# A change to a kernel

A Trainium2 kernel in raw Bass. Each change is traced through the code before it is run; then its result is given, and at the end why.

## The inputs

The reference program's inputs, by name, type and shape:

~~~text
x: float32 [8, 512, 256]
ctx_768: float32 [8, 64, 192]
L0_xattn_ln1_w: float32 [256]
L0_xattn_ln1_b: float32 [256]
L0_xattn_ln2_w: float32 [192]
L0_xattn_ln2_b: float32 [192]
L0_xattn_ln3_w: float32 [256]
L0_xattn_ln3_b: float32 [256]
L0_xattn_Wq: float32 [256, 256]
L0_xattn_Wkv: float32 [192, 512]
L0_xattn_Wproj: float32 [256, 256]
L0_xattn_bproj: float32 [256]
L0_xattn_W1: float32 [256, 1024]
L0_xattn_b1: float32 [1024]
L0_xattn_W2: float32 [1024, 256]
L0_xattn_b2: float32 [256]
L1_xattn_Wq1: float32 [256, 1024]
L1_xattn_Wk1: float32 [256, 1024]
L1_xattn_Wv1: float32 [256, 1024]
L1_xattn_Wo1: float32 [1024, 256]
L1_xattn_bo1: float32 [256]
L1_xattn_Wq2: float32 [256, 1024]
L1_xattn_Wk2: float32 [192, 1024]
L1_xattn_Wv2: float32 [192, 1024]
L1_xattn_Wo2: float32 [1024, 256]
L1_xattn_bo2: float32 [256]
L1_xattn_Wp: float32 [256, 2048]
L1_xattn_bp: float32 [2048]
L1_xattn_Wf: float32 [1024, 256]
L1_xattn_bf: float32 [256]
L1_xattn_g1: float32 [256]
L1_xattn_b1: float32 [256]
L1_xattn_g2: float32 [256]
L1_xattn_b2: float32 [256]
L1_xattn_g3: float32 [256]
L1_xattn_b3: float32 [256]
~~~

## The kernel

This version passes the check below. Parts that the changes do not touch are left out, as marked.

~~~python
import numpy as np
import concourse.bass as bass
# ... lines 3 to 8 stand in the diff
AX = mybir.AxisListType
NB, NT, C, CC, NK, FF = 8, 512, 256, 192, 64, 1024
EPS = 1e-5
P_LN1W, P_LN1B, P_LN2W, P_LN2B, P_LN3W, P_LN3B = 0, 2, 4, 6, 8, 10
P_G1, P_B1, P_G2, P_B2, P_G3, P_B3 = 12, 14, 16, 18, 20, 22
# ... lines 14 to 29 left out
class Line:
    def __init__(self, eng, sem):
        self.eng, self.sem, self.count, self.items, self.seen = eng, sem, 0, [], {}
    def wait(self, *marks):
        for m in marks:
            if m is None:
                continue
            sem, n = m
            if self.seen.get(sem.name, 0) >= n:
                continue
            self.seen[sem.name] = n
            self.items.append((0, self.eng.wait_ge, (sem, n), {}))
    def quiet(self, f, *a, **k):
        self.items.append((0, f, a, k))
    def do(self, f, *a, **k):
        self.items.append((1, f, a, k))
        self.count += 1
        return (self.sem, self.count)
    def last(self):
        return (self.sem, self.count)
# ... lines 50 to 54 left out
class Port:
    def __init__(self, sem):
        self.sem, self.count = sem, 0
    def start(self, line, out, in_):
        line.items.append((16, line.eng.dma_start, (out, in_), {}))
        line.items[-1] = (0, start_dma, (line.eng, out, in_, self.sem), {})
        self.count += 16
        return (self.sem, self.count)
def start_dma(eng, out, in_, sem):
    eng.dma_start(out, in_).then_inc(sem, 16)
def build(nc, x, ctx_in, par, con, bias, wts, out):
    es = ExitStack()
    with es:
        R = es.enter_context(nc.sbuf_tensor("R", [128, NR], FR))
        F = es.enter_context(nc.sbuf_tensor("F", [128, NF], FP))
        PS = es.enter_context(nc.psum_tensor("PS", [128, 4096], FP))
        xs = nc.dram_tensor("xs", [NB, NT, C], FP, kind="Internal").ap()
        sd = nc.dram_tensor("sd", [4, 4096], FP, kind="Internal").ap()
        def sem(n):
            return es.enter_context(nc.semaphore(n))
        pe = Line(nc.tensor, sem("pe_done"))
        act = Line(nc.scalar, sem("act_done"))
        dve = Line(nc.vector, sem("dve_done"))
        pool = Line(nc.gpsimd, sem("pool_done"))
        sp = Line(nc.sync, sem("sp_done"))
        lines = [pe, act, dve, pool, sp]
        pt_x = [Port(sem(f"x_in{i}")) for i in range(4)]
        pt_o = [Port(sem(f"x_out{i}")) for i in range(4)]
        pt_w = [Port(sem(f"w_in{i}")) for i in range(16)]
        pt_c = Port(sem("const_in"))
# ... lines 85 to 89 left out
        def shaped(a, off, dims):
            n = int(np.prod(dims))
            v = a[:, off:off + n]
            names = "abcd"[:len(dims)]
            if len(dims) > 1:
                v = v.rearrange("p (" + " ".join(names) + ") -> p " + " ".join(names),
                                **dict(zip(names, dims)))
            return v
        class Area:
            def __init__(self, a, size, base=0):
                self.a, self.size, self.at, self.base = a, size, base, base
            def take(self, *dims):
                off = self.at
                self.at += int(np.prod(dims))
                assert self.at <= self.size, (self.at, self.size)
                return shaped(self.a, off, dims)
        ra, fa = Area(R, NR), Area(F, NF)
        def pair(*dims):
            return ra.take(*dims), ra.take(*dims)
        def f32(ap):
            return ap.bitcast(FP)
        def bank(i, n=1):
            return PS[:, 512 * i:512 * (i + n)]
        free = [[] for _ in range(8)]
        def barrier():
            marks = [ln.last() for ln in (pe, act, dve, pool)] + [(p.sem, p.count) for p in ports if p.count]
            for ln in lines:
                ln.wait(*marks)
# ... lines 118 to 120 left out
        def one(o, l, r, start, stop, mark=False, share=False):
            f = pe.do if mark else pe.quiet
# ... lines 123 to 127 left out
        def rnd(line, o, i):
            if line is act:
                return act.do(nc.scalar.activation, o, i, ACT.Identity)
            if line is dve:
                return dve.do(nc.vector.tensor_copy, o, i)
            return pool.do(nc.gpsimd.tensor_scalar, o, i, 1.0, 1.0, ALU.mult, ALU.mult)
        def rest(line, o, i, hi):
            return line.do(line.eng.tensor_tensor, o, i, f32(hi), ALU.subtract)
        ident = fa.take(128)
        prm = fa.take(NPAR)
        ve = fa.take(4)
        rstd = fa.take(4)
        mhalf = fa.take(4)
        stt = fa.take(4, 6)
        mv = fa.take(4, 2)
        X = [fa.take(4, C) for _ in range(2)]
        brow = fa.take(C)
# ... lines 145 to 150 stand in the diff
        def view(t, b):
            return t[b].rearrange("(p q) c -> p q c", p=128)
# ... lines 153 to 168 stand in the diff
            for q in range(4):
                m = dve.do(nc.vector.bn_aggr, mv[:, q, :], stt[:, q, :])
            dve.wait(m)
            m = dve.do(nc.vector.tensor_scalar, ve, mv[:, :, 1], EPS, None, ALU.add)
# ... lines 173 to 175 left out
            for q in range(4):
                m = dve.do(nc.vector.tensor_scalar, xt[:, q, 0:n], src[:, q, 0:n], mv[:, q, 0:1],
                           rstd[:, q:q + 1], ALU.subtract, ALU.mult)
            return m
# ... lines 180 to 187 stand in the diff
                for q in range(4):
                    f = pe.do if q == 3 else pe.quiet
                    m = f(nc.tensor.transpose, bank(b0 + k)[:, 128 * q:128 * q + 128],
                          xt[:, q, 128 * k:128 * k + 128], ident)
            act.wait(m)
            for k in range(2):
                ln["b"] = act.do(nc.scalar.activation, xf[:, k, :], bank(b0 + k), ACT.Identity,
                                 scale=prm[:, wcol + k:wcol + k + 1], bias=prm[:, bcol + k:bcol + k + 1])
                free[b0 + k] = [ln["b"]]
        def ln_c(b):
            nh, nl = ns[b % 2]
# ... lines 199 to 235 stand in the diff
            if last:
                store_x(b, dst, x_ready[b])
                x_free[b % len(X)] = x_ready[b]
            return m
        def o_half(W, wk, slots, ready, b, half, bk):
            pe.wait(*free[bk], *ready)
            for q in (2 * half, 2 * half + 1):
                o = bank(bk)[:, 256 * (q % 2):256 * (q % 2) + 256]
                for i, (oh, ol) in enumerate(slots):
                    m = mm3(o, (oh[:, 128 * q:128 * q + 128], ol[:, 128 * q:128 * q + 128]),
                            (W[0][:, wk + i, :], W[1][:, wk + i, :]), i == 0, i == 1, mark=(i == 1))
            xv = X[b % len(X)][:, 2 * half:2 * half + 2, :]
            dve.wait(m, x_ready[b])
            x_ready[b] = dve.do(nc.vector.tensor_tensor, xv,
                                bank(bk).rearrange("p (a c) -> p a c", a=2), xv, ALU.add)
# ... lines 251 to 260 stand in the diff
            KT = pair(2, NT)
            VF = pair(C)
            stage = fa.take(4 * 512)
            self_ = X[2][:, 0:2, :].rearrange("p a b -> p (a b)").rearrange("p (a b) -> p a b", a=4)
            pst = [stage[:, 1024 * i:1024 * i + 1024] for i in range(2)]
            SQ = [fa.take(32) for _ in range(2)]
            SR = [fa.take(32) for _ in range(2)]
            M = fa.take(4, 128)
            OFs, SF, RS = [fa.take(NT) for _ in range(2)], fa.take(NT), fa.take(NT)
            q_s = [pair(NT) for _ in range(3)]
            k_s = [pair(512) for _ in range(3)]
# ... lines 272 to 277 stand in the diff
            pt_c.start(sp, m2f, con[:, K_M2:K_M2 + 256].rearrange("p (a b) -> p a b", a=4))
            m = pt_c.start(sp, self_, con[:, K_S1:K_S1 + 512].rearrange("p (a b) -> p a b", a=4))
# ... lines 280 to 286 stand in the diff
                dve.do(nc.vector.memset, f32(v[1])[:, :, 64:128], 0.0)
            c_ready = rnd(dve, sel, self_)
            z = dve.do(nc.vector.memset, M, 0.0)
            a = stats(cx, CC, cin)
            for k, n in ((0, 128), (1, 64)):
                pe.wait(a)
                for q in range(4):
                    f = pe.do if q == 3 else pe.quiet
                    m = f(nc.tensor.transpose, bank(k)[0:n, 128 * q:128 * q + 128],
                          xt[:, q, 128 * k:128 * k + n], ident)
            act.wait(m)
            for k, n in ((0, 128), (1, 64)):
                m = act.do(nc.scalar.activation, xf[0:n, k, :], bank(k)[0:n, :], ACT.Identity,
                           scale=prm[0:n, P_LN2W + k:P_LN2W + k + 1], bias=prm[0:n, P_LN2B + k:P_LN2B + k + 1])
                dve.wait(m)
                h = rnd(dve, yn[0][0:n, k, :], xf[0:n, k, :])
                dve.wait(h)
                l = rest(dve, yn[1][0:n, k, :], xf[0:n, k, :], yn[0][0:n, k, :])
                dve.wait(l)
                for part in range(2):
# ... lines 307 to 313 stand in the diff
                pe.wait(y, *w["kv"])
                for k, n in ((0, 128), (1, 64)):
                    m = mm3(bank(2 + g), [v[0:n, k, 128 * g:128 * g + 128] for v in Wk],
                            [v[0:n, k, :] for v in yn], k == 0, k == 1, mark=(k == 1))
                act.wait(m)
                h = rnd(act, KT[0][:, g, :], bank(2 + g))
                dve.wait(h)
                kt_ready = rest(dve, KT[1][:, g, :], bank(2 + g), KT[0][:, g, :])
            ln_a(0)
            ln_b(6, P_LN1W, P_LN1B, ln["a"])
            n_ready = {0: ln_c(0)}
            for i in range(6):
                free[i] = [act.last()]
            NU = 2 * NB
            q_rdy, k_rdy, v_rdy, nm_rdy, o_rdy = {}, {}, {}, {}, {}
            s1_done, c_done, d_done = {}, {}, {}
            ex = {"n": 0, "st": [None, None]}
            p_rdy, p_free, pw = {}, {}, {}
            nmr = {"red": None}
            norm = {"of": None, "rs": None, "sq": None}
            vf = {"free": None}
            def A(w_, bk):
                b, g = divmod(w_, 2)
                s = w_ % 3
                pe.wait(n_ready[b], *w["q"], *free[bk])
# ... lines 339 to 343 left out
                act.wait(m, c_done.get(w_ - 3))
# ... lines 345 to 348 left out
            def K(w_):
                b, g = divmod(w_, 2)
                pool.wait(kt_ready, c_ready, c_done.get(w_ - 3))
# ... lines 352 to 356 left out
            def V(b, bk):
                pe.wait(*w["kv"], *free[bk])
# ... lines 359 to 366 left out
            def VM(u):
                pool.wait(vf["rdy"], d_done.get(u - 3))
# ... lines 369 to 383 left out
            def NM(u, bk):
# ... lines 385 to 389 left out
                act.wait(m, c_done.get(u - 1))
# ... lines 391 to 408 left out
            def Ph(t, j, e):
                pool.wait(e, d_done.get((t - 1, j)))
# ... lines 411 to 414 left out
            def D(d, j):
# ... lines 416 to 423 left out
                act.wait(m, norm.get(("m1", d - 1)))
                e1 = act.do(nc.scalar.activation, SF[half, :], bank(bk)[64:128, :], ACT.Identity)
                act.wait(o_rdy.get(d - 2))
                e2 = act.do(nc.scalar.activation, OFs[k][half, :], bank(bk)[0:64, :], ACT.Identity)
                free[bk] = [e2]
                norm["e2", d] = e2
                if j == 1:
                    sp.wait(e1, norm.get(("r", d - 2)))
                    norm["m1", d] = pt_1[k].start(sp, SQ[k], SF[0:128:16, :])
            def N1(d):
                k = d % 2
                dve.wait(norm["m1", d], norm.get(("m2", d - 2)))
                m = dve.do(nc.vector.reciprocal, SR[k], SQ[k])
                norm["r", d] = m
                sp.wait(m)
                norm["m2", d] = m2_ = pt_2[k].start(sp, sd[k].rearrange("(p k) -> p k", k=32), SR[k])
                sp.wait(m2_, norm.get(("mul", d - 1)))
                norm["m3", d] = pt_3[k].start(sp, RS, sd[k].rearrange("(h n) -> h n", h=8).unsqueeze(1)
                                              .to_broadcast([8, 16, NT]))
            def N2(d):
                s, k = d % 4, d % 2
                dve.wait(norm["m3", d], norm["e2", d])
                m = dve.do(nc.vector.tensor_tensor, OFs[k], OFs[k], RS, ALU.mult)
                norm["mul", d] = m
                pool.wait(m, e_done.get(d - 4))
                h = rnd(pool, o_s[s][0], OFs[k])
                pool.wait(h)
# ... lines 451 to 456 stand in the diff
                norm_next = ok(w_) and w_ % 2 == 1 and nb_ < NB
                if ok(t):
                    ex = Cc(t, 0)
# ... lines 460 to 478 left out
                if norm_next:
                    ln_a(nb_)
# ... lines 481 to 491 left out
                if norm_next:
                    ln_b(6, P_LN1W, P_LN1B, ln["a"])
                    n_ready[nb_] = ln_c(nb_)
                if ok(u):
                    VM(u)
                if ok(e) and e % 2 == 1:
                    e_done[e] = e_done[e - 1] = o_proj(Wp, 0, [o_s[(e - 1) % 4], o_s[e % 4]], [o_rdy[e], *w["proj"]],
# ... lines 499 to 517 stand in the diff
            nb = {"n": 0}
            def up(n):
                b, m_ = divmod(n, 8)
                pe.wait(n_ready[b], *w[names[0]])
                bks = []
                for g in range(per):
                    bk = nb["n"] % 4
                    nb["n"] += 1
                    bks.append(bk)
                    c0 = FF * g + 128 * m_
                    pe.wait(*free[bk])
# ... lines 529 to 534 stand in the diff
                if gated:
                    act.wait(m, gfree.get(n - 3))
                    g = act.do(nc.scalar.activation, gf[s], bank(bks[1]), ACT.Gelu,
                               bias=prm[:, P_FBP + 8 + m_:P_FBP + 9 + m_])
                    dve.wait(g, hfree.get(n - 3))
                    h = dve.do(nc.vector.scalar_tensor_tensor, out=hf[s], in0=bank(bks[0]),
                               scalar=prm[:, P_FBP + m_:P_FBP + m_ + 1], in1=gf[s], op0=ALU.add, op1=ALU.mult)
                    gfree[n] = h
                    free[bks[0]], free[bks[1]] = [h], [g]
                else:
                    act.wait(m, hfree.get(n - 3))
                    h = act.do(nc.scalar.activation, hf[s], bank(bks[0]), ACT.Gelu,
                               bias=prm[:, P_FB1 + m_:P_FB1 + m_ + 1])
                    free[bks[0]] = [h]
                pool.wait(h, o_done.get(n - 4))
                hh = rnd(pool, hs[n % 4][0], hf[s])
                dve.wait(hh)
                h_rdy[n] = hfree[n] = rest(dve, hs[n % 4][1], hf[s], hs[n % 4][0])
            def down(n):
# ... lines 554 to 557 left out
                    pe.wait(*free[o0], *free[o0 + 1])
                for q in range(4):
                    o = bank(o0 + q // 2)[:, 256 * (q % 2):256 * (q % 2) + 256]
# ... lines 561 to 567 stand in the diff
                        xv = X[b % len(X)][:, 2 * i:2 * i + 2, :]
                        r = dve.do(nc.vector.tensor_tensor, xv,
                                   bank(o0 + i).rearrange("p (a c) -> p a c", a=2), xv, ALU.add)
                        free[o0 + i] = [r]
                    x_free[b % len(X)] = r
                    store_x(b, dst, r)
            for n in range(N + 2):
                if n < N:
                    up(n)
                    b, m_ = divmod(n, 8)
                    if b + 1 < NB:
                        if m_ == 2:
                            load_x(b + 1, src)
                        if m_ == 4:
                            ln_a(b + 1)
                        if m_ == 6:
                            k = nb["n"] % 4
                            b0 = k if k < 3 else 0
                            ln_b(b0, wcol, bcol, ln["a"])
# ... lines 587 to 595 stand in the diff
            o_s = [pair(NT) for _ in range(2)]
            wk = fa.take(6 * 512)
            pst = [wk[:, 1024 * i:1024 * i + 1024] for i in range(2)]
            OA, OB = wk[:, 2048:2560], wk[:, 2560:3072]
            RS = fa.take(NT)
# ... lines 601 to 609 stand in the diff
                    dve.do(nc.vector.memset, f32(qb[i][h])[low, :], 0.0)
                    k0 = dve.do(nc.vector.memset, f32(kb[i][h])[low, :], 0.0)
            dve.wait(k0)
            for i in range(2):
                for h in range(2):
# ... lines 615 to 623 stand in the diff
            ex = {"n": 0, "st": [None, None]}
            nmr = {"red": None}
            identity = ACT.Identity
            def QK(u, b0, parts):
                b, p = divmod(u, 8)
                i = u % 2
                pe.wait(n_ready[b], *w["q1"], *w["k1"])
                for n in parts:
                    W = (Wq, Wk)[n]
                    pe.wait(*free[b0 + n])
# ... lines 634 to 639 stand in the diff
                            src = bank(b0)[64 * h:64 * h + 64, :]
                            hi = act.do(nc.scalar.activation, qa[i][h][top, :], src, identity)
                            q2 = act.do(nc.scalar.activation, qa[i][h][low, :], src, identity)
                            dve.wait(q2)
                            r = dve.do(nc.vector.tensor_tensor, qb[i][h][top, :], src,
                                       f32(qa[i][h])[top, :], ALU.subtract)
                        q_rdy[u] = [q2, r]
                        free[b0] = [q2, r]
                    else:
                        act.wait(m)
                        for h in range(2):
                            src = bank(b0 + 1)[64 * h:64 * h + 64, :]
                            hi = act.do(nc.scalar.activation, ka[i][h][top, :], src, identity)
                            pool.wait(hi, k0)
                            k2 = rnd(pool, kb[i][h][top, :], f32(ka[i][h])[top, :])
                            dve.wait(hi)
                            r = dve.do(nc.vector.tensor_tensor, ka[i][h][low, :], src,
                                       f32(ka[i][h])[top, :], ALU.subtract)
                        ka_rdy[u], k_rdy[u] = r, [k2, r]
                        free[b0 + 1] = [hi, r]
            def V(u, bk):
# ... lines 661 to 663 left out
                c0 = 128 * p
                pe.wait(n_ready[b], *w["v1"], *free[bk])
                for i in range(2):
                    kt = 2 * half + i
                    o = bank(bk)[:, 256 * i:256 * i + 256]
# ... lines 669 to 674 stand in the diff
                src = bank(bk).rearrange("p (t a e) -> p t a e", t=2, a=2)
                for e in range(2):
                    h = act.do(nc.scalar.activation, v_s[s][0][:, 2 * half:2 * half + 2, :, 128 * e:128 * e + 64],
                               src[:, :, :, 64 * e:64 * e + 64], identity)
                dve.wait(h)
                for e in range(2):
                    r = rest(dve, v_s[s][1][:, 2 * half:2 * half + 2, :, 128 * e:128 * e + 64],
                             src[:, :, :, 64 * e:64 * e + 64],
# ... lines 683 to 685 left out
            def B(u, q, b0):
                i = u % 2
                pe.wait(*q_rdy[u], ka_rdy[u], *free[b0], *free[b0 + 1])
                for h in range(2):
                    m = one(bank(b0 + h), qa[i][h][:, 128 * q:128 * q + 128], ka[i][h], True, True, mark=(h == 1))
                dve.wait(m, nmr["red"], z)
                r = dve.do(nc.vector.tensor_reduce, M[:, q, 0:128:64], bank(b0, 2).rearrange("p (a b) -> p a b", a=2),
                           AX.X, ALU.max)
                free[b0], free[b0 + 1] = [r], [r]
                nmr[q] = r
            def NM(u, bk):
# ... lines 697 to 701 left out
                act.wait(m, c_done.get(u - 2), k0)
# ... lines 703 to 712 left out
            def C2(t, j):
# ... lines 714 to 721 left out
                act.wait(m, ex["st"][n])
# ... lines 723 to 725 left out
            def Pj(t, j, n, e):
                pool.wait(e, p_free.get((t - 1, j)))
                return rnd(pool, P[0][:, j, :], pst[n])
            def Pl(t, j, n, h):
                dve.wait(h)
                l = rest(dve, P[1][:, j, :], pst[n], P[0][:, j, :])
                p_rdy[t, j] = l
                ex["st"][n] = l
            def D(d, j):
# ... lines 735 to 740 left out
                for h in range(2):
                    cs = slice(64 * h, 64 * h + 128)
                    ph, pl = [v[:, j, NT * h:NT * h + NT] for v in P]
                    m = mm3(bank(4 + h), (vh[:, j, i, cs], vl[:, j, i, cs]), (ph, pl), j == 0, j == 3,
                            mark=(h == 1))
# ... lines 746 to 752 stand in the diff
                    act.do(nc.scalar.activation, OA[0:64, :], bank(4)[0:64, :], identity)
                    e2 = act.do(nc.scalar.activation, OA[64:128, :], bank(5)[64:128, :], identity)
                    free[4] = free[5] = [e2]
                    sp.wait(e1, norm.get(("r", d - 2)))
                    pt_1[k].start(sp, SQ[k][0:64, :], OB[64:65, :])
                    norm["m1", d] = pt_1[k].start(sp, SQ[k][64:128, :], OB[0:1, :])
                    norm["e2"] = e2
            def N1(d):
                k = d % 2
                dve.wait(norm["m1", d], norm.get(("m2", d - 2)))
                m = dve.do(nc.vector.reciprocal, SR[k], SQ[k])
                norm["r", d] = m
                sp.wait(m)
                dr = sd[k]
                m2 = pt_2[k].start(sp, dr[0:1024].rearrange("(p k) -> p k", k=8), SR[k])
                norm["m2", d] = m2
                sp.wait(m2, norm.get(("mul", d - 1)))
                for h in range(2):
                    m3 = pt_3[k].start(sp, RS[64 * h:64 * h + 64, :],
                                       dr[512 * h:512 * h + 512].partition_broadcast(64))
                norm["m3", d] = m3
            def N2(d):
                s = d % 2
                pool.wait(norm["m3", d], norm["e2"])
                m = pool.do(nc.gpsimd.tensor_tensor, OA, OA, RS, ALU.mult)
                norm["mul", d] = m
                pool.wait(m, e_done.get(d - 2))
# ... lines 780 to 790 left out
            for s in range(-1, NU + 4):
                t, u, d = s, s + 1, s - 1
                b, p = divmod(max(t, 0), 8)
                for j in range(4):
# ... lines 795 to 800 left out
                    if late:
                        Pl(*late.pop())
# ... lines 803 to 812 left out
                    if ok(t):
                        late.append((t, j, n, Pj(t, j, n, ex_m)))
                    e = s - 2 if j == 3 else s - 3
                    if j % 2 == 1 and 0 <= e < NU and e % 2 == 1:
# ... lines 817 to 819 left out
                    if ok(u) and j in (1, 2):
                        B(u, 2 * j - 2, 2)
                    if ok(d - 1) and j == 0:
# ... lines 823 to 828 stand in the diff
                if t >= 0 and b + 1 < NB:
                    if p == 3:
# ... lines 831 to 839 stand in the diff
            X.append(fa.take(4, C))
            cT = ns[1]
            stage = fa.take(8 * 512)
            pst = [stage[:, 1024 * i:1024 * i + 1024] for i in range(1)]
            OFs = [stage[:, 1024 * i:1024 * i + 1024].rearrange("p (a b) -> p a b", a=2) for i in (1, 2)]
            RS = stage[:, 3072:4096].rearrange("p (a b) -> p a b", a=2)
            SF = fa.take(NT)
            M = fa.take(4, 128)
            one_head = f32(m4)[:, 0, 0:64:32]
            SQ, SR = [fa.take(16) for _ in range(2)], [fa.take(16) for _ in range(2)]
            q_s = [pair(2, NT) for _ in range(2)]
            k_s = [pair(2, 128) for _ in range(3)]
            v_s = [pair(2, 128) for _ in range(4)]
# ... lines 853 to 892 stand in the diff
            p_rdy, p_free = {}, {}
            pf = {"p": None}
            nmr = {"red": None}
            fl = lambda v: v.rearrange("p a b -> p (a b)")
            def A(w_, i, bk):
# ... lines 898 to 900 left out
                pe.wait(n_ready[b], *w["q2"], *free[bk])
                for k in range(2):
                    m = mm3(bank(bk), [v[:, k, 128 * p:128 * p + 128] for v in Wq],
                            [v[:, k, :] for v in ns[b % 2]], k == 0, k == 1, mark=(k == 1))
                act.wait(m, c_done.get(w_ - 2))
# ... lines 906 to 911 stand in the diff
            def KV(w_):
                b, v4 = divmod(w_, 4)
                s = w_ % 4
                pe.wait(y, *w["v2"], *w["k2"], *free[7])
                for k, n in ((0, 128), (1, 64)):
                    mm3(bank(7)[:, 0:256], [v[0:n, k, b, :, :].rearrange("p a b -> p (a b)") for v in cd],
                        [v[0:n, k, 256 * v4:256 * v4 + 256] for v in Wv], k == 0, k == 1)
                for i in range(2):
                    c0 = 128 * (2 * v4 + i)
# ... lines 921 to 926 stand in the diff
                for (hi, lo), src, used in parts:
                    act.wait(m, c_ready, used)
                    for a in range(2):
                        cols = slice(64 * a, 64 * a + 64)
                        sv = src if src.shape[2] == 64 else src[:, :, cols]
                        g = one_head[:, a:a + 1]
                        h = act.do(nc.scalar.activation, hi[:, :, cols], sv, ACT.Identity, scale=g)
                        jobs.append((lo[:, :, cols], sv, g, f32(hi)[:, :, cols]))
                dve.wait(h)
                for lo, sv, g, hi in jobs:
                    m = dve.do(nc.vector.scalar_tensor_tensor, out=lo, in0=sv, scalar=g, in1=hi,
# ... lines 938 to 940 left out
            def B(u, i):
# ... lines 942 to 947 left out
                r = dve.do(nc.vector.tensor_reduce, M[:, :, 64 * i:64 * i + 64:32],
                           bank(bk).rearrange("p (q h k) -> p q h k", q=4, h=2), AX.X, ALU.max)
                free[bk] = [r]
                nmr["r"] = r
            def NM(u, bk):
# ... lines 953 to 957 left out
                act.wait(m, c_done.get(u - 1))
# ... lines 959 to 972 left out
            def Ph(t, e):
                pool.wait(e, d_done.get(t - 1))
# ... lines 975 to 978 left out
            def D(d):
# ... lines 980 to 984 left out
                act.wait(ms, norm.get(("m1", d - 1)))
                e1 = act.do(nc.scalar.activation, SF, bank(4), ACT.Identity)
                free[4] = [e1]
                sp.wait(e1, norm.get(("r", d - 2)))
                norm["m1", d] = pt_1[k].start(sp, SQ[k], SF[0:128:32, :])
                for i in range(2):
                    pe.wait(*free[2 + i])
                    m = mm3(bank(2 + i), [v[:, i, :] for v in v_s[s]], [v[:, i, :] for v in P], True, True, mark=True)
                    act.wait(m, o_rdy.get(d - 2))
# ... lines 994 to 997 left out
            def N1(d):
                k = d % 2
                dve.wait(norm["m1", d], norm.get(("m2", d - 2)))
                m = dve.do(nc.vector.reciprocal, SR[k], SQ[k])
                norm["r", d] = m
                sp.wait(m)
# ... lines 1004 to 1006 left out
                sp.wait(m2, norm.get(("mul", d - 1)))
# ... lines 1008 to 1011 left out
            def N2(d):
                k = d % 2
                dve.wait(norm["m3", d], norm["e2", d])
                m = dve.do(nc.vector.tensor_tensor, fl(OFs[k]), fl(OFs[k]), fl(RS), ALU.mult)
                norm["mul", d] = m
                pool.wait(m, e_done.get(d - 2))
# ... lines 1018 to 1028 left out
            for s in range(-2, NU + 4):
# ... lines 1030 to 1046 left out
                if ok(w_) and w_ % 4 == 3 and nb_ < NB:
                    ln_b(6, P_G2, P_B2, ln["a"])
                    n_ready[nb_] = ln_c(nb_)
# ... lines 1050 to 1058 left out
                    NM(u, 5)
                if ok(e):
                    E(e, 1)
                if ok(w_) and w_ % 4 == 2 and nb_ < NB:
# ... lines 1063 to 1084 stand in the diff
            sp.play()
        @block.tensor
        def _(e):
            pe.play()
        @block.scalar
        def _(e):
            act.play()
        @block.vector
        def _(e):
            dve.play()
# ... lines 1095 to 1101 stand in the diff
      "o2": "L1_xattn_Wo2", "p": "L1_xattn_Wp", "f": "L1_xattn_Wf"}
_COLS = ["L0_xattn_ln1_w", "L0_xattn_ln1_b", "L0_xattn_ln2_w", "L0_xattn_ln2_b", "L0_xattn_ln3_w",
         "L0_xattn_ln3_b", "L1_xattn_g1", "L1_xattn_b1", "L1_xattn_g2", "L1_xattn_b2", "L1_xattn_g3",
         "L1_xattn_b3", "L0_xattn_b1", "L1_xattn_bp"]
# ... lines 1106 to 1111 left out
def kernel(**inputs):
    import concourse.bacc as _bacc
    from concourse.bass_utils import run_bass_kernel_spmd as _run
    nc = _bacc.Bacc("TRN2", target_bir_lowering=False, num_devices=1)
    a = {k: np.asarray(v) for k, v in inputs.items()}
    arrays = {"x": np.ascontiguousarray(a["x"]), "ctx": np.ascontiguousarray(a["ctx_768"]),
              "par": np.ascontiguousarray(np.concatenate([_columns(a[k]) for k in _COLS], axis=1)),
              "con": constants(),
              "bias": np.ascontiguousarray(np.stack([a[k] for k in _ROWS]))}
    for k, name in _W.items():
# ... lines 1122 to 1128 left out
~~~

## The check

Each version is built for the chip and then run in the instruction-level simulator with its race detector on. The run must end, and the outputs must be finite and agree with the reference within bounds. A version can fail by a data race, a semaphore race, a deadlock, NaN or inf, wrong values, a read of memory that it has not written, or a refusal by the build. The simulator fills memory that was never written with NaN and refuses most reads of bytes that still belong to an earlier tile. The race detector takes semaphore waits and drains, with what follows from them, as order. Queue order serves between TensorE's matmuls and transposes, except in the row-tile case below; on another engine it does not order a compute instruction's write after an earlier compute instruction's read, whatever the distance. It also counts as data races, when nothing orders them, two engines on one PSUM bank and 32-partition quadrant, reads included; two matmuls from different row tiles of one tiling mode into one bank and quadrant; and two Pool instructions in which different Q7 cores both read or both write the same 16 partitions, the cores being counted from each operand's start partition. A wait on an engine's compute instruction covers its earlier compute instructions. Most reads of SBUF or PSUM bytes last written under another tensor's name are refused, padding included.

## Change 1, to the kernel above

~~~diff
--- before.py
+++ after.py
@@ -3,6 +3,7 @@
 from concourse import mybir
 from concourse.alu_op_type import AluOpType as ALU
 from contextlib import ExitStack
+from functools import partial
 FP = mybir.dt.float32
 FR = mybir.dt.float32r
 ACT = mybir.ActivationFunctionType
@@ -145,6 +146,8 @@
         xt = fa.take(4, C)
         xf = xt.rearrange("p a b -> p (a b)").rearrange("p (a b) -> p a b", a=2)
         ns = [pair(2, NT) for _ in range(2)]
+        slot = [ra.take(4096) for _ in range(3)]
+        slot_read = [None] * 4
         c_in = pt_c.start(sp, ident, con[:, K_ID:K_ID + 128])
         c_in = pt_c.start(sp, prm, par)
         k_mh = pool.do(nc.gpsimd.memset, mhalf, -0.5)
@@ -153,16 +156,17 @@
         x_ready = {}
         x_free = [None] * 4
         sto = [None] * 4
+        stored = {}
         def load_x(b, src):
-            sp.wait(x_free[b % len(X)], sto[b % len(X)])
+            sp.wait(x_free[b % len(X)], sto[b % len(X)], stored.get(b))
             x_ready[b] = pt_x[b % len(X)].start(sp, X[b % len(X)], view(src, b))
         def store_x(b, dst, done):
             sp.wait(done)
-            sto[b % len(X)] = pt_o[b % len(X)].start(sp, view(dst, b), X[b % len(X)])
-        ln = {"xt_free": None}
+            stored[b] = sto[b % len(X)] = pt_o[b % len(X)].start(sp, view(dst, b), X[b % len(X)])
+        ln = {"xt_free": [], "bias": None}
         n_free = [None, None]
         def stats(src, n, ready):
-            dve.wait(ready, ln["xt_free"], c_in)
+            dve.wait(ready, *ln["xt_free"], c_in)
             for q in range(4):
                 m = dve.do(nc.vector.bn_stats, stt[:, q, :], src[:, q, 0:n])
             dve.wait(m)
@@ -180,8 +184,8 @@
         def ln_a(b):
             ln["a"] = stats(X[b % len(X)], C, x_ready[b])
             pool.wait(ln["a"], b_in[0])
-            x_ready[b] = pool.do(nc.gpsimd.tensor_tensor, X[b % len(X)], X[b % len(X)],
-                                 brow.unsqueeze(1).to_broadcast([128, 4, C]), ALU.add)
+            ln["bias"] = x_ready[b] = pool.do(nc.gpsimd.tensor_tensor, X[b % len(X)], X[b % len(X)],
+                                              brow.unsqueeze(1).to_broadcast([128, 4, C]), ALU.add)
         def ln_b(b0, wcol, bcol, ready):
             for k in range(2):
                 pe.wait(ready, *free[b0 + k])
@@ -199,37 +203,69 @@
             pool.wait(ln["b"], n_free[b % 2])
             m = rnd(pool, nh, xf)
             pool.wait(m)
-            ln["xt_free"] = rest(pool, nl, xf, nh)
-            return ln["xt_free"]
+            m = rest(pool, nl, xf, nh)
+            ln["xt_free"] = [m]
+            return m
         b_in = [None]
         def take_bias(i):
+            sp.wait(ln["bias"])
             b_in[0] = pt_b.start(sp, brow, bias[i].partition_broadcast(128))
-        def weights(names, stage):
+        w = {}
+        def place(key):
+            at = {"w1": 1, "w2": 2, "q1": 0, "k1": 3, "v1": 1, "o1": 2, "q2": 3, "k2": 0, "v2": 1, "o2": 2, "f": 1}
+            if key == "p":
+                return shaped(slot[0], 0, (2, 2 * FF)), shaped(slot[3], 0, (2, 2 * FF)), (0, 3)
+            if key in at:
+                i, off, n = at[key], 0, 2048
+                dims = (8, C) if key in ("w2", "o1", "o2", "f") else (2, 1024)
+            else:
+                i = 0
+                off, n, dims = {"kv": (0, 1024, (2, 512)), "q": (2048, 512, (2, C)), "proj": (3072, 512, (2, C))}[key]
+            return shaped(slot[i], off, dims), shaped(slot[i], off + n, dims), (i,)
+        def split(key):
+            return place(key)[0:2]
+        def fetch(keys, stage, used):
             n_st = stage.shape[1] // 512
-            used = [None] * n_st
-            jobs = []
-            for key, hi, lo in names:
+            steps = []
+            def step(i, key, hi, lo, src, n, cols, slots):
+                s = i % n_st
+                st = stage[0:n, 512 * s:512 * s + cols]
+                sp.wait(*used[s])
+                m = pt_w[s].start(sp, st, src)
+                dve.wait(m, *[slot_read[j] for j in slots])
+                h = rnd(dve, hi, st)
+                eng = pool if i % 3 == 0 else dve
+                eng.wait(h)
+                m = rest(eng, lo, st, hi)
+                used[s] = [m]
+                marks[key][eng is pool] = m
+                w[key] = list(marks[key].values())
+            marks = {key: {} for key in keys}
+            for key in keys:
+                hi, lo, slots = place(key)
                 src = wts[key]
                 rows, cols = src.shape
                 for k in range((rows + 127) // 128):
                     n = min(128, rows - 128 * k)
                     for c0 in range(0, cols, 512):
-                        w = min(512, cols - c0)
-                        jobs.append((key, hi[0:n, k, c0:c0 + w], lo[0:n, k, c0:c0 + w],
-                                     src[128 * k:128 * k + n, c0:c0 + w], n, w))
-            done = {}
-            for i, (key, hi, lo, src, n, w) in enumerate(jobs):
-                s = i % n_st
-                st = stage[0:n, 512 * s:512 * s + w]
-                sp.wait(used[s])
-                m = pt_w[s].start(sp, st, src)
-                dve.wait(m)
-                h = rnd(dve, hi, st)
-                eng = pool if i % 3 == 0 else dve
-                eng.wait(h)
-                used[s] = rest(eng, lo, st, hi)
-                done.setdefault(key, {})[eng is pool] = used[s]
-            return {k: list(v.values()) for k, v in done.items()}
+                        c1 = min(cols, c0 + 512)
+                        steps.append(partial(step, len(steps), key, hi[0:n, k, c0:c1], lo[0:n, k, c0:c1],
+                                             src[128 * k:128 * k + n, c0:c1], n, c1 - c0, slots))
+            return steps
+        def run(steps):
+            while steps:
+                steps.pop(0)()
+        first_n = {}
+        def opening(bi, wcol, bcol, b0):
+            def rows():
+                take_bias(bi)
+                load_x(0, xs)
+            def norm_a():
+                ln_a(0)
+            def norm_b():
+                ln_b(b0, wcol, bcol, ln["a"])
+                first_n[0] = ln_c(0)
+            return [rows, norm_a, norm_b]
         def o_proj(W, wk, slots, ready, b, last, dst, b0=6):
             for half in range(2):
                 m = o_half(W, wk, slots, ready, b, half, b0 + half)
@@ -251,10 +287,9 @@
             free[bk] = [x_ready[b]]
             return m
         def phase1():
-            Wq, Wk, Wp = pair(2, 256), pair(2, 512), pair(2, 256)
+            Wq, Wk, Wp = split("q"), split("kv"), split("proj")
             sel = ra.take(4, 128)
             yd = pair(2, NB, 2, NK)
-            yn = pair(2, NT)
             X.extend(fa.take(4, C) for _ in range(2))
             m1f = fa.take(8, 64)
             m2f = fa.take(4, 64)
@@ -272,6 +307,7 @@
             v_s = [pair(4, 128) for _ in range(3)]
             nm_s = ra.take(NT)
             P = pair(4, NT)
+            yn = P[0][:, 0:2, :], P[0][:, 2:4, :]
             o_s = [pair(NT) for _ in range(4)]
             take_bias(0)
             pt_c.start(sp, m1f, con[:, K_M1:K_M1 + 512].rearrange("p (a b) -> p a b", a=8))
@@ -280,7 +316,7 @@
             cx = X[1][:, :, 0:CC]
             cin = pt_x[1].start(sp, cx, ctx_in.rearrange("b s c -> (b s) c").rearrange("(q p) c -> p q c", p=128))
             load_x(0, x)
-            w = weights([("kv", *Wk), ("q", *Wq), ("proj", *Wp)], stage)
+            run(fetch(("kv", "q", "proj"), stage, [[] for _ in range(4)]))
             dve.wait(m)
             for v in v_s:
                 rnd(dve, v[0][:, :, 64:128], m2f)
@@ -307,7 +343,7 @@
                     for d in range(2):
                         y = dve.do(nc.vector.tensor_copy, yd[part][0:n, k, :, d, :],
                                    f32(yn[part])[0:n, k, :].rearrange("p (b s) -> p b s", b=NB))
-            ln["xt_free"] = l
+            ln["xt_free"] = [l]
             x_free[1] = a
             x_free[2] = c_ready
             for g in range(2):
@@ -451,6 +487,7 @@
                 o_rdy[d] = rest(pool, o_s[s][1], OFs[k], o_s[s][0])
             ok = lambda v: 0 <= v < NU
             st_free, e_done = [None, None], {}
+            ahead = fetch(("w1", "w2"), fa.take(512), [[]])
             for s in range(-2, NU + 4):
                 t, u, w_, d, e = s, s + 1, s + 2, s - 1, s - 3
                 nb_ = w_ // 2 + 1
@@ -499,19 +536,18 @@
                                                        e // 2, True, xs, 2)
                 if ok(w_) and w_ % 2 == 0 and nb_ < NB:
                     load_x(nb_, x)
-        def mlp(gated, bi, wcol, bcol, names, src, dst):
-            W1 = pair(2, 2 * FF if gated else FF)
-            W2 = pair(8, C)
-            stage = fa.take(6 * 512)
+                if s > 0 and ahead:
+                    ahead.pop(0)()
+                if s == NU - 3:
+                    ahead += opening(1, P_LN3W, P_LN3B, 6)
+            run(ahead)
+        def mlp(gated, wcol, bcol, names, src, dst):
+            W1, W2 = split(names[0]), split(names[1])
             hf = [fa.take(NT) for _ in range(3)]
             gf = [fa.take(NT) for _ in range(3)] if gated else None
             hs = [pair(NT) for _ in range(4)]
-            take_bias(bi)
-            load_x(0, src)
-            w = weights([(names[0], *W1), (names[1], *W2)], stage)
-            ln_a(0)
-            ln_b(0, wcol, bcol, ln["a"])
-            n_ready = {0: ln_c(0)}
+            n_ready = dict(first_n)
+            ahead = [] if gated else fetch(("q1", "k1"), fa.take(1024), [[], []])
             N = 8 * NB
             h_rdy, o_done, hfree, gfree = {}, {}, {}, {}
             per = 2 if gated else 1
@@ -529,6 +565,7 @@
                     for k in range(2):
                         m = mm3(bank(bk), [v[:, k, c0:c0 + 128] for v in W1], [v[:, k, :] for v in ns[b % 2]],
                                 k == 0, k == 1, mark=(k == 1))
+                slot_read[1] = m
                 if m_ == 7:
                     n_free[b % 2] = m
                 s = n % 3
@@ -561,7 +598,7 @@
                     lhs = [v[:, 128 * q:128 * q + 128] for v in hs[n % 4]]
                     m = mm3(o, lhs, [v[:, m_, :] for v in W2], m_ == 0 and q % 2 == 0, m_ == 7,
                             mark=(q == 3), share=True)
-                o_done[n] = m
+                o_done[n] = slot_read[2] = m
                 if m_ == 7:
                     dve.wait(m, x_ready[b])
                     for i in range(2):
@@ -587,9 +624,16 @@
                             n_ready[b + 1] = ln_c(b + 1)
                 if n >= 2:
                     down(n - 2)
+                if 40 < n and ahead:
+                    ahead.pop(0)()
+                if n == 56 and not gated:
+                    run(ahead)
+                    ahead = opening(2, P_G1, P_B1, 4)
+                if n == N and not gated:
+                    run(ahead)
+                    run(fetch(("v1",), fa.take(1024), [[], []]))
         def phase3():
-            Wq, Wk, Wv = pair(2, 1024), pair(2, 1024), pair(2, 1024)
-            Wo = pair(8, C)
+            Wq, Wk, Wv, Wo = split("q1"), split("k1"), split("v1"), split("o1")
             ka, kb, qa, qb = [[[ra.take(NT) for _ in range(2)] for _ in range(2)] for _ in range(4)]
             v_s = [pair(4, 2, 192) for _ in range(2)]
             P = pair(4, 2 * NT)
@@ -601,9 +645,6 @@
             M = fa.take(4, 128)
             SQ, SR = [fa.take(8) for _ in range(2)], [fa.take(8) for _ in range(2)]
             top, low = slice(0, 64), slice(64, 128)
-            take_bias(2)
-            load_x(0, xs)
-            w = weights([("q1", *Wq), ("k1", *Wk), ("v1", *Wv), ("o1", *Wo)], wk)
             z = dve.do(nc.vector.memset, M, 0.0)
             for i in range(2):
                 for h in range(2):
@@ -615,9 +656,9 @@
                     k0 = dve.do(nc.vector.memset, f32(kb[i][h])[64:65, :], 1.0)
                 pool.do(nc.gpsimd.memset, f32(v_s[i][0][:, :, :, 64:128]), 1.0)
                 v0 = pool.do(nc.gpsimd.memset, f32(v_s[i][1][:, :, :, 64:128]), 0.0)
-            ln_a(0)
-            ln_b(6, P_G1, P_B1, ln["a"])
-            n_ready = {0: ln_c(0)}
+            n_ready = dict(first_n)
+            ahead = fetch(("o1",), wk[:, 2048:3072], [[], []])
+            run(ahead)
             NU = 8 * NB
             q_rdy, k_rdy, v_rdy, nm_rdy, o_rdy, norm = {}, {}, {}, {}, {}, {}
             c_done, p_rdy, p_free, e_done, ka_rdy = {}, {}, {}, {}, {}
@@ -634,6 +675,7 @@
                     for k in range(2):
                         m = mm3(bank(b0 + n), [v[:, k, 128 * p:128 * p + 128] for v in W],
                                 [v[:, k, :] for v in ns[b % 2]], k == 0, k == 1, mark=(k == 1))
+                    slot_read[3 * n] = m
                     if n == 0:
                         act.wait(m, c_done.get(u - 2))
                         for h in range(2):
@@ -669,6 +711,7 @@
                     for k in range(2):
                         m = mm3(o, [v[:, k, 128 * kt:128 * kt + 128] for v in ns[b % 2]],
                                 [v[:, k, c0:c0 + 256] for v in Wv], k == 0, k == 1, mark=(k == 1))
+                slot_read[1] = m
                 if p == 6 and half == 1:
                     n_free[b % 2] = m
                 act.wait(m, p_free.get((2 * g - 3, 3)), v0)
@@ -746,7 +789,7 @@
                 p_free[d, j] = m
                 if j == 3:
                     k = d % 2
-                    act.wait(m, norm.get(("m1", d - 1)))
+                    act.wait(m, norm.get(("m1", d - 1)), *w["o1"])
                     act.do(nc.scalar.activation, OB[64:65, :], bank(4)[64:65, :], identity)
                     e1 = act.do(nc.scalar.activation, OB[0:1, :], bank(5)[0:1, :], identity)
                     act.wait(o_rdy.get(d - 1))
@@ -823,6 +866,12 @@
                         N1(d - 1)
                     if ok(d - 1) and j == 2:
                         N2(d - 1)
+                    if s == NU - 1 and j == 0:
+                        ahead = opening(3, P_G2, P_B2, 6)
+                        ahead[1:1] = [*fetch(("k2", "q2", "v2"), xt.rearrange("p a b -> p (a b)"),
+                                             [list(ln["xt_free"]) for _ in range(2)]), context]
+                    elif s >= NU - 1 and ahead:
+                        ahead.pop(0)()
                     if j == 2 and p == 6 and t >= 0 and b + 1 < NB:
                         ln_b(6, P_G1, P_B1, ln["a"])
                         n_ready[b + 1] = ln_c(b + 1)
@@ -831,9 +880,25 @@
                         load_x(b + 1, xs)
                     if p == 4:
                         ln_a(b + 1)
+            run(ahead)
+        def context():
+            cx = xt[:, :, 0:CC]
+            sp.wait(*[m for key in ("k2", "q2", "v2") for m in w[key]])
+            cin = pt_c.start(sp, cx, ctx_in.rearrange("b s c -> (b s) c").rearrange("(q p) c -> p q c", p=128))
+            for k, n in ((0, 128), (1, 64)):
+                pe.wait(cin, *free[6 + k])
+                for q in range(4):
+                    f = pe.do if q == 3 else pe.quiet
+                    m = f(nc.tensor.transpose, bank(6 + k)[0:n, 128 * q:128 * q + 128],
+                          cx[:, q, 128 * k:128 * k + n], ident)
+                act.wait(m, n_free[1])
+                h = rnd(act, ns[1][0][0:n, k, :], bank(6 + k)[0:n, :])
+                dve.wait(h)
+                l = rest(dve, ns[1][1][0:n, k, :], bank(6 + k)[0:n, :], ns[1][0][0:n, k, :])
+                free[6 + k] = [l]
+            ln["xt_free"] = [m]
         def phase4():
-            Wq, Wo = pair(2, 1024), pair(8, C)
-            Wk, Wv = pair(2, 1024), pair(2, 1024)
+            Wq, Wk, Wv, Wo = split("q2"), split("k2"), split("v2"), split("o2")
             cd = pair(2, NB, 2, NK)
             m4 = ra.take(2, 128)
             sel = ra.take(2, 128)
@@ -853,40 +918,23 @@
             nm_s = ra.take(NT)
             P = pair(2, NT)
             o_s = [[pair(NT) for _ in range(2)] for _ in range(2)]
-            take_bias(3)
             pt_c.start(sp, M[:, 0:2, :], con[:, K_M4:K_M4 + 256].rearrange("p (a b) -> p a b", a=2))
             m = pt_c.start(sp, M[:, 2:4, :], con[:, K_S4:K_S4 + 256].rearrange("p (a b) -> p a b", a=2))
-            cx = X[1][:, :, 0:CC]
-            cin = pt_x[1].start(sp, cx, ctx_in.rearrange("b s c -> (b s) c").rearrange("(q p) c -> p q c", p=128))
-            load_x(0, xs)
-            w = weights([("k2", *Wk), ("q2", *Wq), ("v2", *Wv), ("o2", *Wo)], stage)
+            wst, wst_used = fa.take(2048), [[] for _ in range(4)]
+            run(fetch(("o2",), wst, wst_used))
             dve.wait(m)
             rnd(dve, m4, M[:, 0:2, :])
             c_ready = rnd(dve, sel, M[:, 2:4, :])
             dve.wait(c_ready)
             z = dve.do(nc.vector.memset, M, 0.0)
             for k, n in ((0, 128), (1, 64)):
-                pe.wait(cin)
-                for q in range(4):
-                    f = pe.do if q == 3 else pe.quiet
-                    m = f(nc.tensor.transpose, bank(k)[0:n, 128 * q:128 * q + 128],
-                          cx[:, q, 128 * k:128 * k + n], ident)
-                x_free[1] = m
-                act.wait(m)
-                h = rnd(act, cT[0][0:n, k, :], bank(k)[0:n, :])
-                dve.wait(h)
-                l = rest(dve, cT[1][0:n, k, :], bank(k)[0:n, :], cT[0][0:n, k, :])
-                dve.wait(l)
                 for part in range(2):
                     for dd in range(2):
                         y = dve.do(nc.vector.tensor_copy, cd[part][0:n, k, :, dd, :],
                                    f32(cT[part])[0:n, k, :].rearrange("p (b s) -> p b s", b=NB))
             n_free[1] = y
-            ln_a(0)
-            ln_b(6, P_G2, P_B2, ln["a"])
-            n_ready = {0: ln_c(0)}
-            for i in range(6):
-                free[i] = [act.last(), dve.last()]
+            n_ready = dict(first_n)
+            ahead = []
             NU = 4 * NB
             q_rdy, k_rdy, v_rdy, nm_rdy, o_rdy, norm = {}, {}, {}, {}, {}, {}
             c_done, d_done, e_done = {}, {}, {}
@@ -906,6 +954,7 @@
                 h = rnd(act, q_s[s][0][:, i, :], bank(bk))
                 dve.wait(h)
                 q_rdy[w_] = rest(dve, q_s[s][1][:, i, :], bank(bk), q_s[s][0][:, i, :])
+                slot_read[3] = m
                 free[bk] = [q_rdy[w_]]
                 if v4 == 3 and i == 1:
                     n_free[b % 2] = m
@@ -921,6 +970,7 @@
                     for k, n in ((0, 128), (1, 64)):
                         m = mm3(bank(7)[:, 256 + 64 * i:320 + 64 * i], [v[0:n, k, c0:c0 + 128] for v in Wk],
                                 [v[0:n, k, b, 0, :] for v in cd], k == 0, k == 1, mark=(k == 1))
+                slot_read[0] = slot_read[1] = m
                 parts = [(k_s[w_ % 3], bank(7)[:, 256:384].rearrange("p (i c) -> p i c", i=2), c_done.get(w_ - 3)),
                          (v_s[s], bank(7)[:, 0:256].rearrange("p (i c) -> p i c", i=2), d_done.get(w_ - 4))]
                 jobs = []
@@ -1063,22 +1113,28 @@
                     ln_a(nb_)
                 if ok(w_) and w_ % 4 == 1 and nb_ < NB:
                     load_x(nb_, xs)
+                if w_ == NU:
+                    ahead = opening(4, P_G3, P_B3, 6)
+                    ahead[1:1] = fetch(("p", "f"), wst, wst_used)
+                for _ in range(4):
+                    if ahead:
+                        ahead.pop(0)()
+            run(ahead)
         def phase(k, words, f, *a):
-            with nc.sbuf_tensor(f"R{k}", [128, words], FR) as r, nc.sbuf_tensor(f"F{k}", [128, NALL - words], FP) as g:
+            total = NALL - (4096 if k > 1 else 0)
+            with nc.sbuf_tensor(f"R{k}", [128, words], FR) as r, nc.sbuf_tensor(f"F{k}", [128, total - words], FP) as g:
                 ra.a, ra.at, ra.size = r, 0, words
-                fa.a, fa.at, fa.size = g, 0, NALL - words
+                fa.a, fa.at, fa.size = g, 0, total - words
                 f(*a)
+                print(k, "R", ra.at, "F", fa.at, total)
             barrier()
-            ln["xt_free"] = None
-            n_free[:] = [None, None]
-            x_ready.clear()
-            x_free[:] = sto[:] = [None] * 4
             del X[2:]
-        phase(1, 32500, phase1)
-        phase(2, 14000, mlp, False, 1, P_LN3W, P_LN3B, ("w1", "w2"), xs, xs)
-        phase(3, 41000, phase3)
-        phase(4, 37600, phase4)
-        phase(5, 28000, mlp, True, 4, P_G3, P_B3, ("p", "f"), xs, out)
+        phase(1, 25088, phase1)
+        slot.append(shaped(es.enter_context(nc.sbuf_tensor("W3", [128, 4096], FR)), 0, (4096,)))
+        phase(2, 14000, mlp, False, P_LN3W, P_LN3B, ("w1", "w2"), xs, xs)
+        phase(3, 24700, phase3)
+        phase(4, 20000, phase4)
+        phase(5, 14000, mlp, True, P_G3, P_B3, ("p", "f"), xs, out)
         block = es.enter_context(nc.Block())
         @block.sync
         def _(e):
@@ -1095,7 +1151,7 @@
         @block.gpsimd
         def _(e):
             pool.play()
-NR, NF, NALL = 4096, 3552, 45512
+NR, NF, NALL = 16384, 3552, 33224
 _W = {"kv": "L0_xattn_Wkv", "q": "L0_xattn_Wq", "proj": "L0_xattn_Wproj", "w1": "L0_xattn_W1",
       "w2": "L0_xattn_W2", "q1": "L1_xattn_Wq1", "k1": "L1_xattn_Wk1", "v1": "L1_xattn_Wv1",
       "o1": "L1_xattn_Wo1", "q2": "L1_xattn_Wq2", "k2": "L1_xattn_Wk2", "v2": "L1_xattn_Wv2",
~~~

### Trace

1. Hunks in order.
 - `partial` is imported. `slot` gives three 4096-word areas in R, and `slot_read` one reader mark per slot.
 - `stored` records block stores. `load_x` waits on `stored.get(b)`. `xt_free` becomes a list.
 - `ln["bias"]` is added and `take_bias` waits on it.
 - `weights` becomes `place`/`split`/`fetch`/`run`, and `opening` is new.
 - Phase 1: weights move to slot 0, `yn` aliases `P[0]`, w1 and w2 are prefetched, and `opening(1, ...)` is added.
 - mlp: q1, k1 and v1 are prefetched, and `opening(2, ...)` is added.
 - Phase 3: o1 is staged in OA/OB. k2, q2 and v2 are staged in `xt`, and `context` and `opening(3, ...)` are added.
 - Phase 4: the context block and the `free` setup go. o2, p and f use `wst`, and `opening(4, ...)` is added.
 - `phase`: the resets go, W3 is allocated, and sizes change.

2. Space.
 - NR + NF + NALL = 16384 + 3552 + 33224 = 53160 words = 212640 bytes, the same sum as 4096 + 3552 + 45512, and under about 208 KiB.
 - After phase 1, W3 takes 4096 words and the phase total drops by 4096.
 - Base R: `ns` 4096 + slots 12288 = 16384, exact.
 - Phase 1 R: sel 512, yd 4096, KT 2048, VF 512, q_s, k_s and v_s 3072 each, nm_s 512, P 4096, o_s 4096 = 25088, exact.
 - Phase 1 F, limit 8136: X 2048, m1f 512, m2f 256, stage 2048, SQ/SR 128, M 512, OFs/SF/RS 2048, prefetch 512 = 8064.
 - Phase 3 R: 8192 + 6144 + 8192 + 2048 = 24576 of 24700. F: 3072 + 512 + 512 + 32 = 4128 of 4428.
 - Phase 4 R: 4096 + 512 + 4096 + 1536 + 2048 + 512 + 2048 + 4096 = 18944 of 20000. F: 1024 + 4096 + 512 + 512 + 64 + 2048 = 8256 of 9128.
 - mlp R is 4096 of 14000. Everything fits.

3. Slot contents over time.
 - Slot 0 holds kv/q/proj (0..2047, 2048..3071, 3072..4095), then q1, k2, and p hi.
 - Slot 1 holds w1, v1, v2, f. Slot 2 holds w2, o1, o2. Slot 3 holds k1, q2, and p lo.
 - `slot.append` runs before phase 2, so `fetch(("q1", "k1"), ...)` finds slot 3.
 - v1 over w1: it runs at `n == N`, when `up(63)` has already set `slot_read[1]`, and `dve.wait(m, *[slot_read[j] for j in slots])` orders it.
 - k2/q2/v2: `slot_read[3 * n]` and `slot_read[1]` come from QK and V. QK's last u = 63 is traced at s = 62, before s = 63.
 - p/f: the steps start at w_ = 32, after A(31) and KV(31). Slots 0, 1 and 3 are marked.
 - o1 and o2 have no reader mark of their own within their phase, but each is fetched after a `barrier()`. A Pool `rest` waits on `h`, which comes after the reader wait.

4. Can two DMAs on one `pt_w` semaphore be in flight, since new fetches start with empty `used`? The Trainium skill (DMA page) warns that a shared semaphore can fill early.
 - Phase 1's prefetch first pops at s = 1. Before that, `load_x(1, x)` made sp wait on `x_free[1] = a`, a DVE mark after the whole first fetch.
 - v1 at n = 64 follows the store at n = 57, whose `sp.wait(done)` is on a DVE mark later than the q1/k1 steps at n = 41..48.
 - o1 and o2 follow barriers. p/f carry `wst_used`. The k2 fetch starts with `xt_free`, and sp has waited on many later DVE marks since o1. This closes.

5. `stored[0]` may be an older count on `pt_o[0]`. In phase 1, block 0 gives 16 and block 4 gives 32. `sp.wait(x_free..., sto..., stored...)` waits for 32 first, and `seen` then drops 16. Later blocks of a phase have their old counts covered by the barrier's port marks. No ambiguous wait arises.

6. `opening` trips.
 - Phase 1: 4 + 8 = 12 steps pop at s = 1..12, the opening is added at 13, and rows run at 14. X has 4 slots; X[0] last held block 4, finished with e = 9 at s = 12.
 - Phase 2: n = 57 calls `down(55)` first, setting `x_free[0]` and `sto[0]` for block 6. Rows then load X[0], norm_a runs at 58 and norm_b at 59 on banks 4 and 5, behind `*free[b0 + k]`.
 - Phase 3: rows run at s = 63, j = 1. Block 6 (e = 55) ended by s = 57. Then come 12 fetches, context, norm_a and norm_b: 16 pops of 19 available.
 - Phase 4: X has 3 slots and X[0] last held block 6, whose last e is 27. Rows run at w_ = 32, s = 30 if w_ is s + 2. With e = s - 3, as phase 1 prints, E(27) is traced just before in the same trip. Phase 4's own line is left out; e = s - 4 would leave a stale `x_free[0]`. That stays as a residual doubt.

7. `xt` as weight stage. The first DMAs wait on `xt_free`, the Pool `rest` that last read `xf`. LN for block 7 ended at s = 54. `context` makes sp wait for all marks of k2, q2 and v2; each DVE or Pool mark covers its engine's earlier ones, and a Pool `rest` had waited on the DVE `rnd`. Transposes wait on `cin`. `ln["xt_free"] = [m]` is the last transpose, so the next `stats` cannot overwrite early.

8. Does `n_free[1]`, V's mark at p = 6, cover QK(63) reading ns[1]? `act.wait(m, n_free[1])` has m on a transpose issued after every QK and V, and a wait on a TensorE instruction covers earlier ones. ACT writes hi and DVE reads it after `dve.wait(h)`. The bank 6/7 reads are serial, and `free[6 + k] = [l]` follows both. Rows 64..127 of k = 1 are never read.

9. OA/OB as o1's stage. ACT waits `*w["o1"]` before the first OB write; the last of 8 steps is i = 7, on DVE, and Pool's mark is listed too. OA follows on the same queue after that wait. Closed.

10. `yn` in `P[0]`. Its readers are the DVE `rest` and copies and the KT matmuls. `Ph` waits `e`, an ACT result of a later matmul, and PE had waited `y`. Ordered.

11. Removed waits.
 - Phase 4's `free[i] = [act.last(), dve.last()]` also carried `c_ready` and `z` to PE. KV has `pe.wait(y, ...)`, and `y` is a DVE mark after both.
 - The `cd` copies read ns[1], written under R's own name before the barrier.
 - `brow` is rewritten only after `sp.wait(ln["bias"])`, and `ln_a` waits for `b_in[0]`.
 - Keeping `x_ready` and `x_free` across phases only adds older marks.

12. Deadlock: every wait names a mark already emitted, so program order is a valid schedule. `w` is no longer assigned in the phases and resolves to the shared dict. `partial` binds the loop values. `marks` is bound before any step runs.

13. Weighing. No fault is found in the printed lines. The riskiest new access is the reuse of `xt` as weight stage and then as context, closed by `sp.wait(*[m for key in ("k2", "q2", "v2") for m in w[key]])` and the new `xt_free`. The residual risk is phase 4's unseen stage offset for X[0]. The forecast is a pass.

Verdict before the run: it passes the check (chance of passing: 80 in 100).

### Result

The version passed the check.

## Why change 1 passed

A near version failed with a data race:

~~~text
RaceCondition: Single-core race (core 0)
WRITE(F4) without proper synchronization with prior op READ(F4) which is Pool instruction #898, but this WRITE is only synchronized with Pool instructions through #897.
Prior Instruction I-26042 :  PL TensorTensor wait:S[dve_done]>=1730 out=[dt.float32r@R_set+14336:[[16384, 128], [1, 256]]] in=[dt.float32@F4_set+1024:[[9128, 128], [1, 256]], dt.float32@R_set+12288:[[16384, 128], [1, 256]]] op=AluOpType.subtract  update:S[pool_done]++1
[cut]
~~~

From that version to this one:

~~~diff
--- before.py
+++ after.py
@@ -790,5 +790,5 @@
                 if j == 3:
                     k = d % 2
-                    act.wait(m, norm.get(("m1", d - 1)))
+                    act.wait(m, norm.get(("m1", d - 1)), *w["o1"])
                     act.do(nc.scalar.activation, OB[64:65, :], bank(4)[64:65, :], identity)
                     e1 = act.do(nc.scalar.activation, OB[0:1, :], bank(5)[0:1, :], identity)
@@ -921,5 +921,6 @@
             pt_c.start(sp, M[:, 0:2, :], con[:, K_M4:K_M4 + 256].rearrange("p (a b) -> p a b", a=2))
             m = pt_c.start(sp, M[:, 2:4, :], con[:, K_S4:K_S4 + 256].rearrange("p (a b) -> p a b", a=2))
-            run(fetch(("o2",), stage, [[] for _ in range(8)]))
+            wst, wst_used = fa.take(2048), [[] for _ in range(4)]
+            run(fetch(("o2",), wst, wst_used))
             dve.wait(m)
             rnd(dve, m4, M[:, 0:2, :])
@@ -1115,5 +1116,5 @@
                 if w_ == NU:
                     ahead = opening(4, P_G3, P_B3, 6)
-                    ahead[1:1] = fetch(("p", "f"), fa.take(2048), [[] for _ in range(4)])
+                    ahead[1:1] = fetch(("p", "f"), wst, wst_used)
                 for _ in range(4):
                     if ahead:
~~~

The easiest break is in the weight stages. Moving LN(0) into `opening` in the previous phase makes `n_ready = dict(first_n)` older than the o2 fetch. In the kernel before the change `n_ready = {0: ln_c(0)}` was a Pool mark traced after every `rest` of `weights`. PE waited on it, and ACT waited on PE, before anything overwrote `stage`.

The near version kept `run(fetch(("o2",), stage, ...))`. Its message names Pool #898 reading F4_set+1024, 256 words, with output at R_set+14336. F4 word 1024 is the start of `stage`, because X's third slot takes words 0..1023. R word 14336 is the low half of o2 (slot 2 at 12288, plus 2048). That is step i = 0 of o2, a Pool `rest`. The unordered writer is cut off. It is likely ACT's first write of `pst[0]`, which aliases `stage[:, 0:1024]`.

`wst, wst_used = fa.take(2048), ...` gives o2 words that no ACT result uses. Phase 3 keeps the sharing with OA/OB and orders it with `*w["o1"]`.

The deciding rule, from the check and the message, is that a write needs a wait covering the earlier read on another engine.

On a chip. No chip run of this version is shown, and a pass in the simulator leaves that open.

The trace in hindsight. The forecast was right. Step 9 came nearest: it closed the phase 3 stage by `*w["o1"]`, and its count holds (8 steps, i = 7 on DVE, i = 6 on Pool). The phase 4 counterpart was never asked. Step 2 only added `wst` to a space sum and step 4 treated o2 only for its DMA semaphores, so the separation from `pst` went unnoticed, as did the loss of the newer `n_ready` in step 11.

Step 6's "ended by s = 57" does not fit the printed condition.

Step 6 rested on left-out lines twice: "ended by s = 57" (the printed condition for e = 55 also holds at s = 58, j = 1, still well before 63), and phase 4's offset for E. The simulator's pass settles the doubt about X[0] there.

To carry over. When a prologue computation moves to an earlier phase, list the later writes that its marks used to order. Check each weight stage that shares words with compute buffers for a wait on the split's last Pool and DVE reads, or for separate words.
